# A change to a kernel

A Trainium2 kernel in raw Bass. Each change is traced through the code before it is run; then its result is given, and at the end why.

## The inputs

From the reference program:

~~~python
kernel_name = 'mk_flamingo_gated_d4_seqx_r8_b2e90d'
~~~

The reference program's inputs, by name, type and shape:

~~~text
x: float32 [8, 128, 128]
ctx_1024: float32 [8, 77, 128]
g_xattn: float32 [4]
g_ffn: float32 [4]
L0_xattn_W: float32 [128, 128]
L0_xattn_b: float32 [128]
L0_ffn_clip_x: float32 [1]
L0_ffn_clip_down: float32 [1]
L0_ffn_w_gate: float32 [352, 128]
L0_ffn_w_up: float32 [352, 128]
L0_ffn_w_down: float32 [128, 352]
L1_xattn_Wq: float32 [128, 128]
L1_xattn_bq: float32 [128]
L1_xattn_Wk: float32 [128, 128]
L1_xattn_bk: float32 [128]
L1_xattn_Wv: float32 [128, 128]
L1_xattn_bv: float32 [128]
L1_xattn_Wo: float32 [128, 128]
L1_xattn_bo: float32 [128]
L1_ffn_w_gate: float32 [512, 128]
L1_ffn_w_up: float32 [512, 128]
L1_ffn_w_down: float32 [128, 512]
L2_xattn_w_sim: float32 [384]
L2_xattn_b_sim: float32 [1]
L2_xattn_W_qv: float32 [512, 128]
L2_xattn_b_qv: float32 [128]
L2_ffn_w_gate: float32 [352, 128]
L2_ffn_w_up: float32 [352, 128]
L2_ffn_w_down: float32 [128, 352]
L3_xattn_w_q: float32 [128, 128]
L3_xattn_w_k: float32 [128, 128]
L3_xattn_w_v: float32 [128, 128]
L3_xattn_w_o: float32 [128, 128]
L3_ffn_W_in: float32 [128, 512]
L3_ffn_b_in: float32 [512]
L3_ffn_W_out: float32 [512, 128]
L3_ffn_b_out: float32 [128]
~~~

## The kernel

This version passes the check below. Parts that the changes do not touch are left out, as marked.

~~~python
from contextlib import ExitStack
import concourse.bass as bass
from concourse import mybir
F32 = mybir.dt.float32
BF16 = mybir.dt.bfloat16
ALU = mybir.AluOpType
ACT = mybir.ActivationFunctionType
AX = mybir.AxisListType
P = 128
B = 8
HB = B // 2
HT = HB * P
S = 77
I0 = 352
I0C = [128, 128, 96]
I1 = 512
ROUND = 12582912.0
# ... lines 18 to 36 left out
UPDATES = [2, 2, H1.units, B, 2, 2, H3.units, 2]
XR = [sum(UPDATES[:l]) for l in range(9)]
# ... lines 39 to 44 left out
def flamingo_stack(nc, x, ctx_in, g_xattn, g_ffn,
# ... lines 46 to 49 left out
    with ExitStack() as ctx:
        def sb(name, shape, dt=F32):
            return ctx.enter_context(nc.sbuf_tensor(name, shape, dt))
        def bank(name, shape=(P, 512), dt=F32):
# ... lines 54 to 76 left out
        SG = sb("SG", [P, 4096])
        H = sb("H", [P, 4096])
        HQ = sb("HQ", [P, 4096])
        HC = sb("HC", [P, 4096], BF16)
        ZC = HC[:, 0:B * P].rearrange("p (b d) -> p b d", b=B)
# ... lines 82 to 89 left out
        U0 = SG[0:S, 2432:2432 + B * P].rearrange("p (b d) -> p b d", b=B)
# ... lines 91 to 93 left out
        PR = SG[:, 1200:1200 + B * S].rearrange("p (b s) -> p b s", b=B)
        PN = SG[:, 1816:1816 + B * S].rearrange("p (b s) -> p b s", b=B)
        PT = HQ[0:S, 2816:2816 + B * P].rearrange("p (b t) -> p b t", b=B)
        WF0 = sb("WF0", [P, 6, P])
        WF0q = SG[:, 0:6 * P].rearrange("p (c d) -> p c d", c=6)
        WF0c = HC[:, 1024:1792].rearrange("p (c d) -> p c d", c=6)
# ... lines 100 to 103 left out
        WD0q = SG[:, 6 * P:6 * P + I0]
        WD0c = HC[:, 1792:2176]
        WD0T = sb("WD0T", [P, 3, P], BF16)
# ... lines 107 to 114 left out
        qs = sb("qs", [P, 4])
        qi = sb("qi", [P, 4])
# ... lines 117 to 143 left out
        QM = SG[:, :].rearrange("p (j b t) -> p j b t", j=4, b=B)
        SP = sb("SP", [P, 2, NCH * P])
        PTT = HQ[:, 0:2 * NCH * P].rearrange("p (u c t) -> p u c t", u=2, c=NCH)
# ... lines 147 to 151 left out
        WF1r = HQ
# ... lines 153 to 193 left out
        W2N, W2U, W2A = (H[:, k * NW2 * 16:(k + 1) * NW2 * 16] for k in range(3))
        F4N = HQ[:, 0:2 * W4]
        F4A = HQ[:, 2 * W4:4 * W4]
        F4T = HC[:, :].bitcast(F32)[:, 0:2 * W4]
        WF2Q = WF2[:, :, :].rearrange("p k s -> p (k s)")
        H2T = A2[:, :].rearrange("p (b c d) -> p b c d", b=B, c=3)
        H2P = [WF1[:, :, :].rearrange("p (b c) d -> p b (c d)", b=HB),
               SG[:, 0:HB * 384].rearrange("p (b d) -> p b d", b=HB)]
# ... lines 202 to 215 left out
        SBK = [bank(f"SBK{i}") for i in range(4)]
        TB = [bank(f"TB{i}") for i in range(2)]
        OB = [bank(f"OB{i}") for i in range(2)]
        TBb = [t[:, :].bitcast(BF16) for t in TB]
        OB1b = OB[1][:, :].bitcast(BF16)
        def signal(name):
            return ctx.enter_context(nc.semaphore(name))
# ... lines 223 to 248 left out
        s_f0_gs = signal("f0_gs")
        s_f0_o = signal("f0_o")
        s_f0_q = signal("f0_q")
        s_f1_cs = signal("f1_cs")
        s_f1_gs = signal("f1_gs")
        s_f1_o = signal("f1_o")
        s_f1_q = signal("f1_q")
        s_f2_o = signal("f2_o")
# ... lines 257 to 262 stand in the diff
        s_f4_r = signal("f4_r")
        s_g_bc = signal("g_bc")
        s_g_max = signal("g_max")
        s_g_pm = signal("g_pm")
        s_g_row = signal("g_row")
        s_gates_act = signal("gates_act")
        s_gelu = signal("gelu")
        s_gu = signal("gu")
        s_h1_code = signal("h1_code")
        s_h1t_psum = signal("h1t_psum")
# ... lines 273 to 278 stand in the diff
        s_hq_psum = signal("hq_psum")
        s_hqt = signal("hqt")
        s_kb1 = signal("kb1")
        s_kb3 = signal("kb3")
        s_kt = signal("kt")
        s_kt_psum = signal("kt_psum")
        s_ld_a0 = signal("ld_a0")
        s_ld_a1 = signal("ld_a1")
# ... lines 287 to 333 left out
        s_wf1_code = signal("wf1_code")
# ... lines 335 to 337 left out
        s_wf1t = signal("wf1t")
# ... lines 339 to 355 left out
        s_z_ready = signal("z_ready")
# ... lines 357 to 365 left out
        def _(eng):
# ... lines 367 to 428 left out
            for g in range(2):
                eng.wait_ge(s_x_ready, XR[7] + g + 1)
# ... lines 431 to 434 left out
        def _(eng):
            v = nc.gpsimd
            steps = [0]
            def step(ins):
                steps[0] += 1
                ins.then_inc(s_pool_step, 1)
            def settle():
                eng.wait_ge(s_pool_step, steps[0])
# ... lines 443 to 445 left out
            step(v.memset(rnd[:, :], ROUND))
# ... lines 447 to 452 left out
            def rsqrt(l, g):
                b = slice(g * HB, (g + 1) * HB)
                eng.wait_ge(s_ln_aggr, HB * (2 * l + g + 1))
                step(v.tensor_scalar(veps[:, b], meanvar[:, b, 1], EPS, None, ALU.add))
                settle()
                v.tensor_tensor(rstd[:, b], veps[:, b], minus_half[:, b], ALU.pow).then_inc(s_rstd, 1)
            def block_keys(hd, kt, kb, mask, name, after):
                eng.wait_ge(s_kt, after)
# ... lines 461 to 484 left out
            eng.wait_ge(s_x_ready, XR[2])
            v.tensor_tensor(blocks(W2N), WF2[:, :, :], spread(w2i), ALU.mult).then_inc(s_wf2_n, 1)
            eng.wait_ge(s_wf2_abs, 2)
            step(v.tensor_tensor(W2A, W2A, minus_rh[:, :].to_broadcast([P, NW2 * 16]), ALU.subtract))
            settle()
            step(v.tensor_tensor(W2U, W2A, W2N, ALU.add))
            settle()
            step(v.tensor_tensor(W2N, W2A, W2U, ALU.subtract))
# ... lines 493 to 500 left out
            for op in (ALU.add, ALU.subtract):
# ... lines 502 to 535 left out
            eng.wait_ge(s_x_ready, XR[7])
            eng.wait_ge(s_tbo, 1)
            v.tensor_tensor(XB[:, :, :], X[:, :, :],
                            tbo[:, :].unsqueeze(1).to_broadcast([P, B, P]), ALU.add).then_inc(s_xb, 1)
        @block.scalar
        def _(eng):
            act = nc.scalar.activation
            def evac(dst, src, name):
                act(dst, src, ACT.Copy).then_inc(name, 1)
# ... lines 545 to 550 left out
            for g in range(2):
                eng.wait_ge(s_tq_psum, g + 1)
                act(TQT[:, g * HB:(g + 1) * HB, :],
                    SBK[1 + g][:, 0:HB * S].rearrange("p (b s) -> p b s", s=S),
                    ACT.Identity, bias=b0col[:, 0:1]).then_inc(s_tqt, 1)
# ... lines 556 to 566 left out
            act(clip_e[:, :], clips[:, :], ACT.Exp, scale=-1.0).then_inc(s_gates_act, 1)
# ... lines 568 to 570 left out
            for g in range(2):
                eng.wait_ge(s_u0_psum, g + 1)
                evac(U0[:, g * HB:(g + 1) * HB, :], OB[g][0:S, :].rearrange("p (b d) -> p b d", d=P), s_u0)
            eng.wait_ge(s_w3t_psum, 1)
            evac(W3T[:, :, :], cols(TB[0]), s_w3t)
            for g, src in enumerate((TB[1], SBK[3])):
                eng.wait_ge(s_ct2_psum, g + 1)
                act(CR[:, g * HB:(g + 1) * HB, :],
                    src[0:1, 0:HB * S].rearrange("p (b s) -> p b s", s=S),
                    ACT.Identity, bias=bsim[0:1, 0:1]).then_inc(s_cr, 1)
# ... lines 581 to 587 left out
            for g in range(2):
                eng.wait_ge(s_a0_o, g + 1)
                act(half(TMP, g), cols(OB[g]), ACT.Relu).then_inc(s_a0_relu, 1)
# ... lines 591 to 597 left out
            evac(WD0T[:, 0:2, :], TBb[1][:, 0:2 * P].rearrange("p (c d) -> p c d", d=P), s_wf0t)
            evac(WD0T[0:96, 2, :], TBb[1][0:96, 2 * P:3 * P], s_wf0t)
            eng.wait_ge(s_wf0_psum, 3)
            evac(wd0row[:, :], SBK[3][:, 0:P], s_wf0t)
            for g in range(2):
                eng.wait_ge(s_kt_psum, g + 1)
                act(half(KT1, g), SBK[g][:, 0:HB * S].rearrange("p (b s) -> p b s", s=S),
                    ACT.Identity, bias=bk1[:, 0:1]).then_inc(s_kt, 1)
            eng.wait_ge(s_v_ones, 2)
            for g in range(2):
                eng.wait_ge(s_v_psum, g + 1)
                evac(V1[:, g * HB:(g + 1) * HB, :, 0:H1.e].rearrange("p b h e -> p (b h) e"),
                     OB[g][0:S, :].rearrange("p (k e) -> p k e", e=H1.e), s_v)
            act(bq1s[:, :], bq1[:, :], ACT.Copy, scale=float(H1.e) ** -0.5).then_inc(s_act_step, 1)
# ... lines 612 to 614 left out
            for k in range(3):
                act(WF1r[:, 512 * k:512 * (k + 1)], WF1[:, 4 * k:4 * k + 4, :].rearrange("p c d -> p (c d)"),
                    ACT.Copy, scale=wscale[:, k:k + 1], bias=ROUND).then_inc(s_wf1_sum, 1)
            nc.scalar.preload_act_table(ACT.Silu)
            for n in range(6):
                g, c = divmod(n, 3)
                r = I0C[c]
                if n == 0:
                    eng.wait_ge(s_f0_gs, 1)
                eng.wait_ge(s_gu, n + 1)
                act(SG[0:r, c * 1024 + g * HT:c * 1024 + (g + 1) * HT], SBK[2 * (n % 2)][0:r, :],
                    ACT.Silu, scale=gs0[0:r, c:c + 1]).then_inc(s_silu, 1)
            eng.wait_ge(s_wf1_round, 1)
            act(WF1c[:, :, :].rearrange("p c d -> p (c d)"), WF1r[:, 0:1536], ACT.Copy,
                bias=-ROUND).then_inc(s_wf1_code, 1)
# ... lines 630 to 635 stand in the diff
                     SBK[2 + g][0:S, :].rearrange("p (k e) -> p k e", e=H3.e), s_v)
            for k in range(3):
# ... lines 638 to 648 stand in the diff
                for g in range(2):
                    eng.wait_ge(s_qt_psum, 2 * (l // 4) + g + 1)
                    if qbias is not None:
                        eng.wait_ge(s_act_step, 1)
                        act(half(QT, g), cols(TB[g]), ACT.Identity, bias=qbias, scale=qscale).then_inc(s_qt, 1)
                    else:
                        act(half(QT, g), cols(TB[g]), ACT.Copy, scale=qscale).then_inc(s_qt, 1)
                if l == 2:
                    eng.wait_ge(s_wf2_n, 1)
                    act(W2A, W2N, ACT.Abs, scale=4194304.0).then_inc(s_wf2_abs, 1)
                    eng.wait_ge(s_wf2_abs, 1)
                    act(W2A, W2A, ACT.Relu, bias=minus_rh[:, 0:1]).then_inc(s_wf2_abs, 1)
                for k in range(hd.units + 2):
# ... lines 662 to 666 left out
                    if k >= 2:
                        eng.wait_ge(s_a_ot, n - 1)
                        src = OB[1][:, 0:hd.ub * P].rearrange("p (b d) -> p b d", d=P)
                        if obias is not None:
                            act(OT[:, 0:hd.ub, :], src, ACT.Identity, bias=obias).then_inc(s_a_ote, 1)
# ... lines 672 to 689 left out
            for g in range(2):
                eng.wait_ge(s_zc_psum, 2 + g + 1)
                evac(half(ZCT, g), TBb[g][:, 0:HT].rearrange("p (b d) -> p b d", d=P), s_zct)
            nc.scalar.preload_act_table(ACT.Silu)
            eng.wait_ge(s_f1_gs, 2)
            def silu1(batches):
                for b in batches:
                    eng.wait_ge(s_gu, 6 + b + 1)
                    act(SG[:, b * 512:(b + 1) * 512], SBK[2 * (b % 2)][:, :], ACT.Silu,
                        scale=gs1[:, b:b + 1]).then_inc(s_silu, 1)
            def scale1(pair):
                eng.wait_ge(s_f1_cs, pair + 1)
                for b in (2 * pair, 2 * pair + 1):
                    act(HQ[:, b * 512:(b + 1) * 512], H[:, b * 512:(b + 1) * 512], ACT.Copy,
                        scale=cs1[:, b:b + 1], bias=ROUND).then_inc(s_f1_q, 1)
# ... lines 705 to 720 left out
            for g in range(2):
                eng.wait_ge(s_hq_psum, g + 1)
                evac(half(HQT, g), cols(OB[g]), s_hqt)
            def f4_abs(n, nb):
                at = slice(n % 2 * W4, n % 2 * W4 + nb * 16)
                eng.wait_ge(s_f4_n, n + 1)
                act(F4A[:, at], F4N[:, at], ACT.Abs, scale=4194304.0).then_inc(s_f4_abs, 1)
            def silu2(batches):
                for b in batches:
                    eng.wait_ge(s_gu, 14 + b + 1)
                    act(SG[:, b * I0:(b + 1) * I0], SBK[2 * (b % 2)][:, 0:I0], ACT.Silu).then_inc(s_silu, 1)
# ... lines 732 to 747 left out
            f4_abs(5, NB4)
            h2_transposed(range(4, 8))
            nc.scalar.preload_act_table(ACT.Exp)
            attention(6, H3, float(H3.e) ** -0.5, None, None, H1.units)
            nc.scalar.preload_act_table(ACT.Gelu)
            eng.wait_ge(s_f3_gs, 1)
            for n in range(8):
                g, c = divmod(n, 4)
# ... lines 756 to 761 stand in the diff
            ts, tt, stt = v.tensor_scalar, v.tensor_tensor, v.scalar_tensor_tensor
            steps = [0]
            def step(ins):
                steps[0] += 1
                ins.then_inc(s_dve_step, 1)
                return steps[0]
            def settle():
                eng.wait_ge(s_dve_step, steps[0])
# ... lines 770 to 777 left out
            def stats_of(l, g, updates=None):
                if l == 0:
                    eng.wait_ge(s_ld_x[g], 16)
                else:
                    eng.wait_ge(s_x_ready, updates)
                for b in range(g * HB, (g + 1) * HB):
                    step(v.bn_stats(stats[:, b, :], X[:, b, :]))
                settle()
                for b in range(g * HB, (g + 1) * HB):
                    v.bn_aggr(meanvar[:, b, :], stats[:, b, :]).then_inc(s_ln_aggr, 1)
            def normalise(l, g):
                eng.wait_ge(s_rstd, 2 * l + g + 1)
                for b in range(g * HB, (g + 1) * HB):
                    ts(Z[:, b, :], X[:, b, :], meanvar[:, b, 0:1], rstd[:, b:b + 1],
                       ALU.subtract, ALU.mult).then_inc(s_z_ready, 1)
            def layernorm(l, stats=True):
                for g in range(2):
                    if stats:
                        stats_of(l, g, XR[l])
                for g in range(2):
                    normalise(l, g)
            def global_max(k, src, axis):
                absmax(pm[:, 0:1], src, axis).then_inc(s_g_pm, 1)
                eng.wait_ge(s_g_row, k + 1)
                v.tensor_reduce(gm[0:1, k:k + 1], OB[0][0:1, 0:P], AX.X, ALU.max).then_inc(s_g_max, 1)
# ... lines 803 to 807 left out
            step(v.memset(H[96:P, 2048:3072], 0.0))
# ... lines 809 to 812 left out
           mask[:, :], ident[:, :].rearrange("p (q h e) -> p h q e", q=4, e=hd.e), AX.XY, ALU.add).then_inc(s_hmasks, 1)
            step(v.tensor_reduce(qmask[:, :], ident[:, :].rearrange("p (j r) -> p j r", j=4), AX.X, ALU.add))
            def softmax_in(g, n):
# ... lines 816 to 818 left out
                tt(half(PR, g), cols(SBK[g], S),
                   mx[:, hb(g)].unsqueeze(2).to_broadcast([P, HB, S]), ALU.subtract).then_inc(s_s_sub, 1)
            def softmax_out(g, n):
                eng.wait_ge(s_s_exp, n)
                step(v.tensor_reduce(sm[:, hb(g)], half(PR, g), AX.X, ALU.add))
                settle()
                step(v.reciprocal(rc[:, hb(g)], sm[:, hb(g)]))
# ... lines 826 to 836 left out
            step(v.reciprocal(wf0i[:, :], wf0s[:, :]))
            step(v.reciprocal(wd0i[:, :], wd0s[:, :]))
# ... lines 839 to 842 left out
            ts(WF0c[:, :, :], WF0q[:, :, :], ROUND, ROUND, ALU.add, ALU.subtract).then_inc(s_wf0_code, 1)
            ts(WD0c[:, 0:I0], WD0q[:, :], ROUND, ROUND, ALU.add, ALU.subtract).then_inc(s_wf0_code, 1)
# ... lines 845 to 852 left out
            step(v.reciprocal(sig[:, :], clip_1[:, :]))
            eng.wait_ge(s_ld_a2, 64)
            eng.wait_ge(s_ct, 2)
            ts(R2T[:, :, :], CT[:, :, :], w3col[:, 2:3], w3col[:, 0:1], ALU.mult, ALU.add).then_inc(s_r2t, 1)
            eng.wait_ge(s_ld_f2, 80)
            step(absmax(w2a, WF2[:, :, :]))
            settle()
            step(ts(w2s, w2a, 1.0 / 6.0, 1e-12, ALU.mult, ALU.max))
            settle()
            ts(w2m, w2s, -1.0, None, ALU.mult).then_inc(s_wf2_scale, 1)
            v.reciprocal(w2i, w2s).then_inc(s_wf2_scale, 1)
            for g in range(2):
                eng.wait_ge(s_a0_relu, g + 1)
                stt(half(X, g), half(TMP, g), tg[:, 0:1], half(X, g), ALU.mult, ALU.add).then_inc(s_x_ready, 1)
            for g in range(2):
                stats_of(1, g, g + 1)
            eng.wait_ge(s_wf1_mean, 1)
            step(ts(wmean[:, :], SBK[2][:, 0:3], 1.0 / (I1 * P), 1e-5, ALU.mult, ALU.max))
            settle()
            v.reciprocal(wscale[:, :], wmean[:, :]).then_inc(s_wf1_scale, 1)
            layernorm(1, stats=False)
            eng.wait_ge(s_z_ready, 4 * HB)
            global_max(0, Z[:, :, :], AX.XY)
            step(ts(qs[:, 0:1], OB[0][:, P:P + 1], sig[:, 0:1], 1.0 / 127.0, ALU.mult, ALU.mult))
            settle()
            step(v.reciprocal(qi[:, 0:1], qs[:, 0:1]))
            ts(gs0[:, :], wf0s[:, :], qs[:, 0:1], None, ALU.mult).then_inc(s_f0_gs, 1)
            settle()
            for g in range(2):
                step(ts(half(TMP, g), half(Z, g), qi[:, 0:1], 127.0, ALU.mult, ALU.min))
            settle()
            for g in range(2):
                ts(half(ZQ, g), half(TMP, g), -128.0, ROUND, ALU.max, ALU.add).then_inc(s_z_q, 1)
            eng.wait_ge(s_wf1_sum, 6)
            ts(WF1r[:, 0:1536], WF1r[:, 0:1536], ROUND + 1.0, ROUND - 1.0, ALU.min, ALU.max).then_inc(s_wf1_round, 1)
            for g in range(2):
                eng.wait_ge(s_zc_psum, g + 1)
                ts(half(ZCT, g), cols(TB[g]), ROUND, None, ALU.subtract).then_inc(s_zct0, 1)
            for n in range(6):
                g, c = divmod(n, 3)
                r = I0C[c]
                at = slice(c * 1024 + g * HT, c * 1024 + (g + 1) * HT)
                eng.wait_ge(s_silu, n + 1)
                eng.wait_ge(s_f0_gs, 1)
                stt(H[0:r, at], SBK[2 * (n % 2) + 1][0:r, :], gs0[0:r, 3 + c:4 + c], SG[0:r, at],
                    ALU.mult, ALU.mult).then_inc(s_h_ready, 1)
                eng.wait_ge(s_h_ready, n + 1)
                step(absmax(hm[0:r, n:n + 1], H[0:r, at]))
            settle()
            global_max(1, hm[:, 0:6], AX.X)
            step(ts(qs[:, 1:2], OB[0][:, P:P + 1], sig[:, 1:2], 1.0 / 127.0, ALU.mult, ALU.mult))
            settle()
            step(v.reciprocal(qi[:, 1:2], qs[:, 1:2]))
            step(ts(hscale[:, 0:1], qs[:, 1:2], tg[:, 4:5], None, ALU.mult))
# ... lines 907 to 918 stand in the diff
                step(stt(half(TMP, g), cols(OB[g]), hscale[:, 0:1],
                         wd0row[:, :].unsqueeze(1).to_broadcast([P, HB, P]), ALU.mult, ALU.mult))
            settle()
            for g in range(2):
                tt(half(X, g), half(TMP, g), half(X, g), ALU.add).then_inc(s_x_ready, 1)
            def attention(l, hd, units_before):
                gate = l // 2
                for g in range(2):
                    eng.wait_ge(s_qt, 2 * (l // 4) + g + 1)
                    for j in range(4):
                        ts(QM[:, j, hb(g), :], half(QT, g), qmask[:, j:j + 1], None, ALU.mult).then_inc(s_qm, 1)
                def update(u):
                    n = units_before + u
                    eng.wait_ge(s_a_y, n + 1)
                    b = slice(u * hd.ub, (u + 1) * hd.ub)
                    stt(X[:, b, :], OB[1][:, 256:256 + hd.ub * P].rearrange("p (b d) -> p b d", d=P),
                        tg[:, gate:gate + 1], X[:, b, :], ALU.mult, ALU.add).then_inc(s_x_ready, 1)
                def divide(u):
                    n = units_before + u
                    eng.wait_ge(s_a_o, n + 1)
                    o = OB[0][:, 0:hd.ub * hd.out].rearrange("p (k e) -> p k e", e=hd.e + 1)
                    k = hd.ub * hd.n
                    step(v.reciprocal(rcu[:, 0:k], o[:, :, hd.e]))
# ... lines 942 to 946 left out
                def maxima_and_differences(u):
# ... lines 948 to 955 left out
                    def less(j, top_done):
                        eng.wait_ge(s_dve_step, top_done)
                        src = SBK[j][:, 0:4 * S].rearrange("p (b h s) -> p b h s", b=hd.ub, s=S)
                        most = mxu[:, 4 * (u % 2) + j, :].rearrange("p (b h) -> p b h", b=hd.ub)
                        tt(view[:, :, j * hd.cols:(j + 1) * hd.cols].rearrange("p b (h s) -> p b h s", s=S),
                           src, most.unsqueeze(3).to_broadcast([P, hd.ub, hd.per_quad, S]),
                           ALU.subtract).then_inc(s_a_sub, 1)
                    done = top(0)
                    for j in range(1, 4):
                        before, done = done, top(j)
                        less(j - 1, before)
                    less(3, done)
                for k in range(-1, hd.units + 2):
                    if k + 1 < hd.units:
                        maxima_and_differences(k + 1)
                    if 1 <= k <= hd.units:
                        divide(k - 1)
                    if k >= 2:
                        update(k - 2)
                        if (k - 1) * hd.ub == HB:
                            stats_of(l + 1, 0, XR[l] + k - 1)
                stats_of(l + 1, 1, XR[l + 1])
            for g in range(2):
                stats_of(2, g, XR[1] + g + 1)
            normalise(2, 0)
            normalise(2, 1)
            eng.wait_ge(s_winr, 1)
            step(absmax(wina[:, :], WINT[:, :, :]))
            eng.wait_ge(s_ld_f3, 112)
            step(absmax(wouta[:, :], WOUT[:, :, :]))
            settle()
            step(ts(wins[:, :], wina[:, :], 1e-8, 1.0 / 127.0, ALU.max, ALU.mult))
            step(ts(wouts[:, :], wouta[:, :], 1e-8, 1.0 / 127.0, ALU.max, ALU.mult))
            settle()
            v.reciprocal(wini[:, :], wins[:, :]).then_inc(s_win_scale, 1)
            v.reciprocal(wouti[:, :], wouts[:, :]).then_inc(s_win_scale, 1)
# ... lines 992 to 994 left out
            ts(tbo[:, :], OB[0][:, 0:P], tg[:, 7:8], None, ALU.mult).then_inc(s_tbo, 1)
            eng.wait_ge(s_z_ready, 8 * HB)
# ... lines 997 to 1001 left out
            step(v.reciprocal(qi1[:, :], qa1[:, :]))
# ... lines 1003 to 1009 left out
            for g in range(2):
                ts(half(ZC, g), half(ZQ, g), ROUND, ROUND, ALU.add, ALU.subtract).then_inc(s_z_q, 1)
            def inner1(b):
                eng.wait_ge(s_silu, 6 + b + 1)
                tt(H[:, b * 512:(b + 1) * 512], SBK[2 * (b % 2) + 1][:, :],
                   SG[:, b * 512:(b + 1) * 512], ALU.mult).then_inc(s_h_ready, 1)
            def top1(b):
                eng.wait_ge(s_h_ready, 6 + b + 1)
                return step(absmax(hm1[:, b:b + 1], H[:, b * 512:(b + 1) * 512]))
# ... lines 1019 to 1026 left out
            def inverse1(p, done):
                eng.wait_ge(s_dve_step, done)
                step(ts(co1[:, pair_of(p)], hr1[:, pair_of(p)], td1[:, 0:1], None, ALU.mult))
                return step(v.reciprocal(cr1[:, pair_of(p)], hr1[:, pair_of(p)]))
# ... lines 1031 to 1034 left out
            def codes1(b):
                eng.wait_ge(s_h1t_psum, b + 1)
                ts(HC[:, b * 512:(b + 1) * 512], TB[b % 2][:, :], ROUND, None, ALU.subtract).then_inc(s_h1_code, 1)
            def update1(g):
                for b in range(g * HB, (g + 1) * HB):
                    eng.wait_ge(s_f1_o, HB * (b // HB + 1))
                    stt(X[:, b, :], OB[b // HB][:, (b % HB) * P:(b % HB + 1) * P], co1[:, b:b + 1], X[:, b, :],
                        ALU.mult, ALU.add).then_inc(s_x_ready, 1)
# ... lines 1043 to 1069 left out
            stats_of(4, 0, XR[3] + HB)
# ... lines 1071 to 1074 left out
            stats_of(4, 1, XR[4])
# ... lines 1076 to 1083 left out
            ts(be[:, 0, :], TB[0][0:B, 0:P], bm[:, 0:1], None, ALU.subtract).then_inc(s_bt_sub, 1)
            eng.wait_ge(s_bt_exp, 1)
            step(v.reciprocal(bm[:, 2:3], bm[:, 1:2]))
# ... lines 1087 to 1095 left out
            for b in range(B):
                stt(WAD[:, b, :], WQV[:, 3, :], hcT[:, b:b + 1], WQV[:, 0, :], ALU.mult, ALU.add).then_inc(s_wad, 1)
# ... lines 1098 to 1100 left out
            def fp4_numbers(n, src, nb):
# ... lines 1102 to 1110 left out
                step(v.reciprocal(f4i[:, at], f4s[:, at]))
# ... lines 1112 to 1114 left out
            def fp4_round(n, nb):
                at = slice(n % 2 * W4, n % 2 * W4 + nb * 16)
                eng.wait_ge(s_f4_abs, n + 1)
                step(stt(F4T[:, at], F4A[:, at], ROUND_HALVES, F4N[:, at], ALU.max, ALU.add))
                settle()
                stt(F4N[:, at], F4A[:, at], ROUND_HALVES, F4T[:, at], ALU.max, ALU.subtract).then_inc(s_f4_r, 1)
            def fp4_z(g):
                eng.wait_ge(s_z_ready, 10 * HB + HB * (g + 1))
                fp4_numbers(g, half(Z, g).rearrange("p b (k s) -> p (b k) s", s=16), HB * P // 16)
            def inner2(b):
                eng.wait_ge(s_silu, 14 + b + 1)
                tt(H[:, b * I0:(b + 1) * I0], SBK[2 * (b % 2) + 1][:, 0:I0], SG[:, b * I0:(b + 1) * I0],
                   ALU.mult).then_inc(s_h_ready, 1)
            def fp4_inner(q):
                eng.wait_ge(s_h_ready, 14 + 2 * q + 2)
                fp4_numbers(2 + q, H[:, 2 * q * I0:(2 * q + 2) * I0].rearrange("p (k s) -> p k s", s=16), NB4)
            for g in range(2):
                eng.wait_ge(s_a2_y, g + 1)
                stt(half(X, g), cols(SBK[g]), tg[:, 2:3], half(X, g), ALU.mult, ALU.add).then_inc(s_x_ready, 1)
                stats_of(5, g, XR[4] + g + 1)
# ... lines 1135 to 1152 left out
            for g in range(2):
                eng.wait_ge(s_f2_o, g + 1)
                stt(half(X, g), cols(OB[g]), tg[:, 6:7], half(X, g), ALU.mult, ALU.add).then_inc(s_x_ready, 1)
                stats_of(6, g, XR[5] + g + 1)
# ... lines 1157 to 1159 left out
            eng.wait_ge(s_z_ready, 16 * HB)
            global_max(2, Z[:, :, :], AX.XY)
            step(ts(qs[:, 2:3], OB[0][:, P:P + 1], 1e-8, 1.0 / 32767.0, ALU.max, ALU.mult))
            settle()
            step(v.reciprocal(qi[:, 2:3], qs[:, 2:3]))
            ts(gs3[:, :], wins[:, :], qs[:, 2:3], None, ALU.mult).then_inc(s_f3_gs, 1)
            settle()
            for g in range(2):
                ts(half(ZQ, g), half(Z, g), qi[:, 2:3], ROUND, ALU.mult, ALU.add).then_inc(s_z_q, 1)
            for g in range(2):
                eng.wait_ge(s_zc_psum, 4 + g + 1)
                ts(half(ZT, g), cols(TB[g]), ROUND, None, ALU.subtract).then_inc(s_zct3, 1)
            for n in range(8):
                g, c = divmod(n, 4)
                eng.wait_ge(s_gelu, n + 1)
                step(absmax(hm[:, n:n + 1], H[:, c * 1024 + g * HT:c * 1024 + (g + 1) * HT]))
            settle()
# ... lines 1177 to 1190 stand in the diff
                stt(half(TMP, g), cols(OB[g]), hscale[:, 1:2], half(XB, g), ALU.mult, ALU.add).then_inc(s_x_ready, 1)
        @block.tensor
        def _(eng):
            mm = nc.tensor.matmul
            tr = nc.tensor.transpose
            def half(t, g):
                return t[:, g * HB:(g + 1) * HB, :]
            def halves(g):
                return [(i, g * HB + i) for i in range(HB)]
            def keep_busy(n, bank_):
                for _ in range(n):
                    mm(bank_[:, :], identb[:, :], identb[:, :].unsqueeze(1).to_broadcast([P, 4, P]),
                       start=True, stop=True)
            eng.wait_ge(s_consts, 1)
            keep_busy(7, OB[0])
            eng.wait_ge(s_ld_ctx, 16)
            for g in range(2):
                for i, b in halves(g):
# ... lines 1209 to 1213 left out
            for g in range(2):
                eng.wait_ge(s_ct, g + 1)
                mm(SBK[1 + g][:, 0:HB * S], W0T[:, :], half(CT, g).rearrange("p b s -> p (b s)"),
                   start=True, stop=True).then_inc(s_tq_psum, 1)
            def transpose_z(l, g, n, src=None, name=s_z_ready, sig=s_zt_psum):
                eng.wait_ge(name, n)
                for i, b in halves(g):
# ... lines 1221 to 1225 left out
            for g in range(2):
                eng.wait_ge(s_zt, g + 1)
                for i, b in halves(g):
                    last = mm(SBK[g][:, i * S:(i + 1) * S], ZT[:, b, :], TQT[:, b, :], start=True, stop=True)
                last.then_inc(s_scores, 1)
            for g in range(2):
                for i, b in halves(g):
                    o = OB[g][0:S, i * P:(i + 1) * P]
                    mm(o, CT[:, b, :], W0T[:, :], start=True, stop=False)
                    last = mm(o, ones[0:1, 0:S], b0row[:, :], start=False, stop=True)
# ... lines 1236 to 1242 left out
            for g, dst in enumerate((TB[1], SBK[3])):
                mm(dst[0:1, 0:HB * S], w3col[:, 1:2], half(CT, g).rearrange("p b s -> p (b s)"),
                   start=True, stop=True).then_inc(s_ct2_psum, 1)
            def transpose_p(g, n):
                eng.wait_ge(s_s_norm, n)
                for i, b in halves(g):
                    last = tr(SBK[2 + g][0:S, i * P:(i + 1) * P], PN[:, b, :], ident[:, :])
                last.then_inc(s_pt_psum, 1)
# ... lines 1251 to 1254 left out
            for g in range(2):
                eng.wait_ge(s_pt, g + 1)
                for i, b in halves(g):
                    last = mm(OB[g][:, i * P:(i + 1) * P], PT[:, b, :], U0[:, b, :], start=True, stop=True)
# ... lines 1259 to 1261 left out
            mm(SBK[2][:, 0:3], ones[:, :], wsum[:, :], start=True, stop=True).then_inc(s_wf1_mean, 1)
# ... lines 1263 to 1268 left out
            for c in range(3):
                r = I0C[c]
# ... lines 1271 to 1273 left out
            mm(SBK[3][:, 0:P], ones[:, :], diag[:, :], start=True, stop=True).then_inc(s_wf0_psum, 1)
            def keys_values(wk, wv, banks):
                for g in range(2):
                    mm(SBK[g][:, 0:HB * S], wk, half(CT, g).rearrange("p b s -> p (b s)"),
                       start=True, stop=True).then_inc(s_kt_psum, 1)
                for g in range(2):
                    for i, b in halves(g):
                        last = mm(banks[g][0:S, i * P:(i + 1) * P], CT[:, b, :], wv, start=True, stop=True)
# ... lines 1282 to 1285 left out
            keys_values(WK1[:, :], WV1[:, :], OB)
# ... lines 1287 to 1291 left out
            def global_max(k):
                eng.wait_ge(s_g_pm, k + 1)
                tr(OB[0][0:1, 0:P], pm[:, 0:1], ident[:, :]).then_inc(s_g_row, 1)
                eng.wait_ge(s_g_max, k + 1)
                mm(OB[0][:, P:P + 1], ones[0:1, :], gm[0:1, k:k + 1], start=True, stop=True).then_inc(s_g_bc, 1)
            eng.wait_ge(s_v, 2)
            eng.wait_ge(s_kt, 2)
            keep_busy(4, SBK[0])
            global_max(0)
            keep_busy(4, SBK[0])
# ... lines 1302 to 1304 left out
            eng.wait_ge(s_kt, 2)
            eng.wait_ge(s_winr, 1)
            for n in range(6):
                g, c = divmod(n, 3)
                r = I0C[c]
                if c == 0:
                    eng.wait_ge(s_zct0, g + 1)
                if n == 1:
                    eng.wait_ge(s_wf0t, 4)
                if n >= 2:
                    eng.wait_ge(s_h_ready, n - 1)
                rhs = half(ZCT, g).rearrange("p b t -> p (b t)")
                mm(SBK[2 * (n % 2)][0:r, :], WF0T[:, c, 0:r], rhs, start=True, stop=True)
                mm(SBK[2 * (n % 2) + 1][0:r, :], WF0T[:, 3 + c, 0:r], rhs, start=True, stop=True).then_inc(s_gu, 1)
# ... lines 1319 to 1324 stand in the diff
                if k == 2:
                    eng.wait_ge(s_wf1t, 1)
# ... lines 1327 to 1343 stand in the diff
                    transpose_z(l, g, HB * (2 * l + g + 1))
                for g in range(2):
                    eng.wait_ge(s_zt, ZTN[l] + g + 1)
                    mm(TB[g][:, :], wq, half(ZT, g).rearrange("p b t -> p (b t)"), start=True, stop=True).then_inc(s_qt_psum, 1)
                eng.wait_ge(kname, B)
                qn = 2 * (l // 4)
                def scores(u):
                    n = units_before + u
                    for j in range(4):
                        eng.wait_ge(s_qm, 4 * (qn + (u * hd.ub) // HB) + j + 1)
                        if u > 0:
                            eng.wait_ge(s_a_sub, 4 * (n - 1) + j + 1)
                        for i in range(hd.ub):
                            b = u * hd.ub + i
                            last = mm(SBK[j][:, i * hd.cols:(i + 1) * hd.cols], QM[:, j, b, :],
# ... lines 1359 to 1372 left out
                def apply_values(u):
# ... lines 1374 to 1379 left out
                    for i in range(hd.ub):
                        for c in range(hd.ch):
# ... lines 1382 to 1384 left out
                            last = mm(OB[0][:, at:at + k], PTT[:, u % 2, i * hd.ch + c, :],
# ... lines 1386 to 1388 left out
                def transpose_heads(u):
# ... lines 1390 to 1392 left out
                    for i in range(hd.ub):
                        last = tr(OB[1][:, i * P:(i + 1) * P], ON[:, i, :], ident[:, :])
                    last.then_inc(s_a_ot, 1)
                def output(u):
                    eng.wait_ge(s_a_ote, units_before + u + 1)
                    for i in range(hd.ub):
                        o = OB[1][:, 256 + i * P:256 + (i + 1) * P]
                        last = mm(o, OT[:, i, :], wo, start=True, stop=bo is None)
                        if bo is not None:
                            last = mm(o, ones[0:1, :], bo, start=False, stop=True)
                    last.then_inc(s_a_y, 1)
                scores(0)
                for k in range(hd.units + 2):
                    if k + 1 < hd.units:
                        scores(k + 1)
                    if k >= hd.units:
                        keep_busy(2, SBK[0])
                    if k >= 2:
                        transpose_heads(k - 2)
                    if k >= hd.units:
                        keep_busy(2, SBK[0])
# ... lines 1414 to 1419 left out
            attention(2, H1, WQ1[:, :], WO1[:, :], bo1[:, :], KB1, None, s_kb1, VC1, s_vc1_placed, 16 * N_PLACE1,
                      0, XR[2])
# ... lines 1422 to 1427 left out
            for c in range(3):
                r = I0C[c]
                last = tr(SBK[2][0:r, c * P:(c + 1) * P], WF2Q[:, (6 + c) * P:(6 + c) * P + r], ident[:, :])
            last.then_inc(s_wf2_psum, 1)
            eng.wait_ge(s_win_code, 1)
            for c in range(4):
                last = tr(SBK[3][:, c * P:(c + 1) * P], WIN[:, c, :], ident[:, :])
            last.then_inc(s_win_psum, 1)
            eng.wait_ge(s_a_on, H1.units)
            mm(OB[0][:, 0:P], ones[0:1, :], bout[:, :], start=True, stop=True).then_inc(s_tbo_psum, 1)
            eng.wait_ge(s_x_ready, XR[3])
            keep_busy(8, OB[1])
            for g in range(2):
                eng.wait_ge(s_z_q, 2 + g + 1)
                for i, b in halves(g):
                    last = tr(TBb[g][:, i * P:(i + 1) * P], ZC[:, b, :], identb[:, :])
                last.then_inc(s_zc_psum, 1)
            eng.wait_ge(s_wf1t, 3)
            eng.wait_ge(s_wf2t, 4)
            eng.wait_ge(s_wint, 1)
            def gate_up1(batches):
                for b in batches:
# ... lines 1450 to 1453 left out
                    mm(SBK[2 * (b % 2)][:, :], ZCT[:, b, :], WF1T[:, 0:4, :].rearrange("p c d -> p (c d)"),
                       start=True, stop=True)
                    mm(SBK[2 * (b % 2) + 1][:, :], ZCT[:, b, :], WF1T[:, 4:8, :].rearrange("p c d -> p (c d)"),
                       start=True, stop=True).then_inc(s_gu, 1)
            def transpose_h1(batches):
                for b in batches:
# ... lines 1460 to 1462 left out
                    for c in range(4):
                        last = tr(TB[b % 2][:, c * P:(c + 1) * P], HQ[:, b * 512 + c * P:b * 512 + (c + 1) * P],
                                  ident[:, :])
                    last.then_inc(s_h1t_psum, 1)
            def down1(batches):
                for b in batches:
                    if b == 0:
                        eng.wait_ge(s_tbo, 1)
                    if b == HB:
                        eng.wait_ge(s_x_ready, XR[3])
                    eng.wait_ge(s_h1_code, b + 1)
                    for c in range(4):
                        last = mm(OB[b // HB][:, (b % HB) * P:(b % HB + 1) * P],
                                  HC[:, b * 512 + c * P:b * 512 + (c + 1) * P], WF1T[:, 8 + c, :],
                                  start=(c == 0), stop=(c == 3))
                    last.then_inc(s_f1_o, 1)
            gate_up1(range(0, 6))
            transpose_h1(range(0, 2))
            gate_up1(range(6, 8))
            for p in range(1, 4):
# ... lines 1483 to 1489 stand in the diff
                transpose_z(4, g, HB * (8 + g + 1))
                keep_busy(2, SBK[3])
                eng.wait_ge(s_zt, ZTN[4] + g + 1)
                mm(SBK[g][:, 0:HB * S], ones[0:1, :], CR[0:1, g * HB:(g + 1) * HB, :].rearrange("p b s -> p (b s)"),
                   start=True, stop=False)
# ... lines 1495 to 1507 stand in the diff
            for g in range(2):
                transpose_p(g, 2 + g + 1)
            for g in range(2):
                eng.wait_ge(s_pt, 2 + g + 1)
                for i, b in halves(g):
                    last = mm(OB[g][:, i * P:(i + 1) * P], C[:, b, :], PT[:, b, :], start=True, stop=True)
                last.then_inc(s_hq_psum, 1)
            eng.wait_ge(s_ld_qv, 32)
            eng.wait_ge(s_wad, B)
            for g in range(2):
                eng.wait_ge(s_zht, g + 1)
                for i, b in halves(g):
                    o = SBK[g][:, i * P:(i + 1) * P]
                    mm(o, ZT[:, b, :], WAD[:, b, :], start=True, stop=False)
                    mm(o, HQT[:, b, :], WQV[:, 1, :], start=False, stop=False)
# ... lines 1523 to 1529 stand in the diff
                if b % HB == 0:
                    eng.wait_ge(s_zt, ZTN[5] + b // HB + 1)
                if b == 0:
                    eng.wait_ge(s_x_ready, XR[5])
                if b >= 2:
                    eng.wait_ge(s_h_ready, 14 + b - 1)
                mm(SBK[2 * (b % 2)][:, 0:2 * P], ZT[:, b, :], WF2T[:, 0:2, :].rearrange("p c d -> p (c d)"),
                   start=True, stop=True)
                mm(SBK[2 * (b % 2)][:, 2 * P:I0], ZT[:, b, :], WF2T[:, 2, 0:96], start=True, stop=True)
# ... lines 1539 to 1545 stand in the diff
                    last = mm(OB[b // HB][:, (b % HB) * P:(b % HB + 1) * P], H2T[:, b, c, :], WD2T[:, c, :],
                              start=(c == 0), stop=(c == 2))
                if b % HB == HB - 1:
                    last.then_inc(s_f2_o, 1)
            for b in range(B):
                eng.wait_ge(s_f4_done, 2 + b // 2 + 1)
                if b % HB == 0:
                    eng.wait_ge(s_pads, 3 + b // HB)
# ... lines 1554 to 1556 left out
                    eng.wait_ge(s_zt, ZTN[5] + 2)
                for c in range(3):
                    last = tr(TB[b % 2][:, c * P:(c + 1) * P], H2P[b // HB][:, b % HB, c * P:(c + 1) * P], ident[:, :])
                last.then_inc(s_h2t_psum, 1)
                if b >= 1:
                    down2(b - 1)
            down2(B - 1)
            attention(6, H3, W3T[:, 0, :], W3T[:, 3, :], None, KB3, None, s_kb3, VC3, s_vc3_placed, 16 * N_PLACE3,
# ... lines 1565 to 1573 stand in the diff
                g, c = divmod(n, 4)
                if c == 0:
                    eng.wait_ge(s_zct3, g + 1)
                if n >= 4:
                    eng.wait_ge(s_gelu, n - 3)
                mm(SBK[n % 4][:, :], WINT[:, c, :], half(ZT, g).rearrange("p b t -> p (b t)"),
                   start=True, stop=True).then_inc(s_gu, 1)
            eng.wait_ge(s_gelu, 8)
            keep_busy(2, SBK[0])
            global_max(3)
            keep_busy(12, SBK[0])
            eng.wait_ge(s_x_ready, XR[7])
            for g in range(2):
                eng.wait_ge(s_f3_code, g + 1)
                for i, b in halves(g):
                    for c in range(4):
                        last = mm(OB[g][:, i * P:(i + 1) * P], HQ[:, c * 1024 + b * P:c * 1024 + (b + 1) * P],
# ... lines 1591 to 1612 left out
~~~

## The check

Each version is built for the chip and then run in the instruction-level simulator with its race detector on. The run must end, and the outputs must be finite and agree with the reference within bounds. A version can fail by a data race, a semaphore race, a deadlock, NaN or inf, wrong values, a read of memory that it has not written, or a refusal by the build. The simulator fills memory that was never written with NaN and refuses most reads of bytes that still belong to an earlier tile.

## Change 1, to the kernel above

~~~diff
--- before.py
+++ after.py
@@ -257,6 +257,8 @@
         s_f3_code = signal("f3_code")
         s_f3_gs = signal("f3_gs")
         s_f3_o = signal("f3_o")
+        s_f3_q = signal("f3_q")
+        s_f3_qi = signal("f3_qi")
         s_f4_abs = signal("f4_abs")
         s_f4_done = signal("f4_done")
         s_f4_n = signal("f4_n")
@@ -273,6 +275,7 @@
         s_h2t = signal("h2t")
         s_h2t_psum = signal("h2t_psum")
         s_h_code = signal("h_code")
+        s_h_code_b = signal("h_code_b")
         s_h_ready = signal("h_ready")
         s_hc_psum = signal("hc_psum")
         s_hmasks = signal("hmasks")
@@ -630,6 +633,10 @@
             for g in range(2):
                 eng.wait_ge(s_kt_psum, g + 3)
                 evac(half(KT3, g), SBK[g][:, 0:HB * S].rearrange("p (b s) -> p b s", s=S), s_kt)
+            eng.wait_ge(s_f0_q, 1)
+            act(HC[:, 0:3072].rearrange("p (c t) -> p c t", c=3)[:, :, 0:HT],
+                HQ[:, 0:3072].rearrange("p (c t) -> p c t", c=3)[:, :, 0:HT],
+                ACT.Copy, bias=-ROUND).then_inc(s_h_code, 1)
             for g in range(2):
                 eng.wait_ge(s_v_psum, g + 3)
                 evac(V3[:, g * HB:(g + 1) * HB, :, 0:H3.e].rearrange("p b h e -> p (b h) e"),
@@ -638,11 +645,6 @@
                 eng.wait_ge(s_wf1_psum, k + 1)
                 evac(WF1T[:, 4 * k:4 * k + 4, :],
                      TBb[k % 2][:, 0:HT].rearrange("p (b d) -> p b d", d=P), s_wf1t)
-            for g in range(2):
-                eng.wait_ge(s_f0_q, g + 1)
-                hv = HQ[:, 0:3072].rearrange("p (c t) -> p c t", c=3)[:, :, g * HT:(g + 1) * HT]
-                cv = HC[:, 0:3072].rearrange("p (c t) -> p c t", c=3)[:, :, g * HT:(g + 1) * HT]
-                act(cv, hv, ACT.Copy, bias=-ROUND).then_inc(s_h_code, 1)
             def attention(l, hd, qscale, qbias, obias, units_before):
                 for g in range(2):
                     z_transposed(l, g)
@@ -756,6 +758,10 @@
                 eng.wait_ge(s_gu, 22 + n + 1)
                 act(H[:, c * 1024 + g * HT:c * 1024 + (g + 1) * HT], SBK[n % 4][:, :], ACT.Gelu,
                     scale=gs3[:, c:c + 1], bias=bin3[:, c:c + 1]).then_inc(s_gelu, 1)
+            eng.wait_ge(s_f3_qi, 1)
+            act(SG[:, :].rearrange("p (c t) -> p c t", c=4)[:, :, HT:2 * HT],
+                H[:, :].rearrange("p (c t) -> p c t", c=4)[:, :, HT:2 * HT],
+                ACT.Copy, scale=qi[:, 3:4], bias=ROUND).then_inc(s_f3_q, 1)
         @block.vector
         def _(eng):
             v = nc.vector
@@ -907,12 +913,13 @@
             settle()
             def h3(t, g, n=3):
                 return t[:, 0:n * 1024].rearrange("p (c t) -> p c t", c=n)[:, :, g * HT:(g + 1) * HT]
+            eng.wait_ge(s_wf1_code, 1)
             for g in range(2):
                 step(ts(h3(SG, g), h3(H, g), qi[:, 1:2], 127.0, ALU.mult, ALU.min))
-            settle()
-            eng.wait_ge(s_wf1_code, 1)
-            for g in range(2):
+                settle()
                 ts(h3(HQ, g), h3(SG, g), -128.0, ROUND, ALU.max, ALU.add).then_inc(s_f0_q, 1)
+            eng.wait_ge(s_f0_q, 2)
+            ts(h3(HC, 1), h3(HQ, 1), ROUND, None, ALU.subtract).then_inc(s_h_code_b, 1)
             eng.wait_ge(s_wf0t, 4)
             for g in range(2):
                 eng.wait_ge(s_f0_o, g + 1)
@@ -1177,14 +1184,14 @@
             global_max(3, hm[:, :], AX.X)
             step(ts(qs[:, 3:4], OB[0][:, P:P + 1], 1e-8, 1.0 / 32767.0, ALU.max, ALU.mult))
             settle()
-            step(v.reciprocal(qi[:, 3:4], qs[:, 3:4]))
+            v.reciprocal(qi[:, 3:4], qs[:, 3:4]).then_inc(s_f3_qi, 1)
             step(ts(hscale[:, 1:2], qs[:, 3:4], tg[:, 7:8], None, ALU.mult))
-            settle()
-            for g in range(2):
-                step(ts(h3(SG, g, 4), h3(H, g, 4), qi[:, 3:4], ROUND, ALU.mult, ALU.add))
-            settle()
-            for g in range(2):
-                ts(h3(HQ, g, 4), h3(SG, g, 4), ROUND, None, ALU.subtract).then_inc(s_f3_code, 1)
+            eng.wait_ge(s_f3_qi, 1)
+            step(ts(h3(SG, 0, 4), h3(H, 0, 4), qi[:, 3:4], ROUND, ALU.mult, ALU.add))
+            settle()
+            ts(h3(HQ, 0, 4), h3(SG, 0, 4), ROUND, None, ALU.subtract).then_inc(s_f3_code, 1)
+            eng.wait_ge(s_f3_q, 1)
+            ts(h3(HQ, 1, 4), h3(SG, 1, 4), ROUND, None, ALU.subtract).then_inc(s_f3_code, 1)
             eng.wait_ge(s_xb, 1)
             for g in range(2):
                 eng.wait_ge(s_f3_o, g + 1)
@@ -1319,6 +1326,15 @@
             global_max(1)
             eng.wait_ge(s_h_ready, 6)
             keys_values(W3T[:, 1, :], W3T[:, 2, :], SBK[2:4])
+            for g in range(2):
+                eng.wait_ge((s_h_code, s_h_code_b)[g], 1)
+                for i, b in halves(g):
+                    for c in range(3):
+                        r = I0C[c]
+                        last = mm(OB[g][:, i * P:(i + 1) * P],
+                                  HC[0:r, c * 1024 + b * P:c * 1024 + (b + 1) * P], WD0T[0:r, c, :],
+                                  start=(c == 0), stop=(c == 2))
+                last.then_inc(s_f0_o, 1)
             eng.wait_ge(s_wf1_code, 1)
             eng.wait_ge(s_zct0, 2)
             for k in range(3):
@@ -1327,17 +1343,6 @@
                 for c in range(4):
                     last = tr(TBb[k % 2][:, c * P:(c + 1) * P], WF1c[:, 4 * k + c, :], identb[:, :])
                 last.then_inc(s_wf1_psum, 1)
-            eng.wait_ge(s_kt, 4)
-            keep_busy(0, SBK[0])
-            for g in range(2):
-                eng.wait_ge(s_h_code, g + 1)
-                for i, b in halves(g):
-                    for c in range(3):
-                        r = I0C[c]
-                        last = mm(OB[g][:, i * P:(i + 1) * P],
-                                  HC[0:r, c * 1024 + b * P:c * 1024 + (b + 1) * P], WD0T[0:r, c, :],
-                                  start=(c == 0), stop=(c == 2))
-                last.then_inc(s_f0_o, 1)
             def attention(l, hd, wq, wo, bo, kb, kbn, kname, vc, vname, vcount, units_before, x_before):
                 keep_busy(16, SBK[3])
                 for g in range(2):
@@ -1483,7 +1488,7 @@
                 down1(range(2 * p - 2, 2 * p))
                 transpose_h1(range(2 * p, 2 * p + 2))
             down1(range(6, 8))
-            keep_busy(14, SBK[3])
+            keep_busy(1, SBK[3])
             eng.wait_ge(s_cr, 2)
             eng.wait_ge(s_r2t, 1)
             for g in range(2):
@@ -1495,13 +1500,11 @@
                 for i, b in halves(g):
                     last = mm(SBK[g][:, i * S:(i + 1) * S], ZT[:, b, :], R2T[:, b, :], start=False, stop=(i == 3))
                 last.then_inc(s_scores, 1)
-                keep_busy(2, SBK[3])
             eng.wait_ge(s_mx_ready, 1)
             tr(TB[0][0:B, 0:P], mxc[:, :], ident[:, :]).then_inc(s_bt_row, 1)
             eng.wait_ge(s_bt_norm, 1)
             tr(TB[1][:, 0:B], bt[:, :], ident[0:B, 0:B]).then_inc(s_bt_col, 1)
             eng.wait_ge(s_ba, 1)
-            keep_busy(0, SBK[3])
             for b in range(B):
                 last = mm(TB[0][:, b:b + 1], Z[:, b, :], ba[:, b:b + 1], start=True, stop=True)
             last.then_inc(s_hc_psum, 1)
@@ -1523,7 +1526,8 @@
                     mm(o, ZHT[:, b, :], WQV[:, 2, :], start=False, stop=False)
                     last = mm(o, ones[0:1, :], bqv[0:1, 0, :], start=False, stop=True)
                 last.then_inc(s_a2_y, 1)
-            keep_busy(30, OB[0])
+            eng.wait_ge(s_z_ready, 11 * HB)
+            keep_busy(34, OB[0])
             for g in range(2):
                 transpose_z(5, g, 1 + g, ZQ, s_f4_done)
             for b in range(B):
@@ -1539,7 +1543,6 @@
                 mm(SBK[2 * (b % 2) + 1][:, 0:2 * P], ZT[:, b, :], WF2T[:, 3:5, :].rearrange("p c d -> p (c d)"),
                    start=True, stop=True)
                 mm(SBK[2 * (b % 2) + 1][:, 2 * P:I0], ZT[:, b, :], WF2T[:, 5, 0:96], start=True, stop=True).then_inc(s_gu, 1)
-            keep_busy(2, OB[0])
             def down2(b):
                 eng.wait_ge(s_h2t, b + 1)
                 for c in range(3):
@@ -1565,9 +1568,9 @@
                       H1.units, XR[6])
             eng.wait_ge(s_a_sub, 4 * (H1.units + H3.units))
             eng.wait_ge(s_a_on, H1.units + H3.units)
-            keep_busy(16, SBK[0])
+            keep_busy(20, SBK[0])
             global_max(2)
-            keep_busy(6, SBK[0])
+            keep_busy(2, SBK[0])
             for g in range(2):
                 transpose_z(7, g, 4 + g + 1, ZQ, s_z_q, s_zc_psum)
             for n in range(8):
~~~

### Trace

1. Hunks in order.
 - New semaphores `s_f3_q`, `s_f3_qi`, `s_h_code_b`.
 - Scalar: the two-trip `s_h_code` loop after the WF1T evacuations goes. One `act` on the g=0 columns of HQ into HC now stands before the V3 evacuation.
 - Scalar tail: new `act` from H to SG, g=1 columns, scaled by `qi[:, 3:4]`, raises `s_f3_q`.
 - Vector FFN0: `s_wf1_code` wait moved up, `settle()` per half, HC half 1 written here, raises `s_h_code_b`.
 - Vector FFN3: half 0 quantised here, half 1 read from the scalar engine's SG.
 - Tensor: FFN0 down products (OB) moved ahead of the WF1 transposes (TBb). `s_kt` 4 wait removed, `s_h_code` 2 wait replaced.
 - Tensor: `keep_busy` counts on SBK[3], OB[0], SBK[0] change, and an `s_z_ready` wait of 11*HB is added.

2. FFN0 quantisation, g=0: SG columns 0:512, 1024:1536, 2048:2560 are written by a `step`, settled, then HQ at the same columns. HQ aliases WF1r, whose reader is the scalar WF1c `act`. The moved `eng.wait_ge(s_wf1_code, 1)` precedes both HQ writes. For g=1 the SG write is disjoint from the SG read of g=0. Closed.

3. Does the HC write hit WF0c (1024:1792) or WD0c (1792:2176) while the tensor engine still reads them? Tensor waits `s_wf0t` 4 at n=1, so the transposes of those codes were evacuated. Vector passed `s_silu` 6, hence `s_gu` 6. The scalar write follows `s_f0_q` 1. Both writers are ordered. Half 1 reads HQ after `eng.wait_ge(s_f0_q, 2)`, which only both vector increments can meet. The two HC writers touch disjoint columns.

4. Deadlock around the moved scalar wait: scalar issues KT3 evacuations, then waits `s_f0_q` 1. Vector needs `s_wf1_code` (raised earlier by scalar) and `global_max(1)` (tensor, before `keys_values`). Tensor then waits `s_h_code` 1, raised without V3. No cycle in the printed lines.

5. FFN0 products write OB[0] and OB[1]. The last OB[0] reader is the vector `step(ts(qs[:, 1:2], OB[0][:, P:P + 1]...))`, settled before `s_f0_q`, hence before `s_h_code`. OB[1] was read by the V1 evacuation, covered by `s_v` 2. WD0T is covered by `s_wf0t` 4. The sources are HC halves 0 and 1, each waited for under its own name. Good.

6. The removed `s_kt` 4 wait protected SBK[0] and SBK[1] against KT3 reads. Scalar raises `s_h_code` after those reads, and the Trainium skill's PSUM page calls the scalar queue strict FIFO. Later tensor writes follow `s_h_code` 1. SBK[2] and SBK[3] hold V3, read by scalar after `s_h_code`. `attention` opens with `keep_busy(16, SBK[3])`. Before it, the k=2 transpose waits `s_wf1t` 1, raised after both V3 evacuations in scalar order. That closes as well.

7. TB banks, by hand. Tensor k=0 writes TB[0], k=1 writes TB[1], k=2 waits `s_wf1t` 1 and writes TB[0]. Scalar reads TB[0] (`s_wf1t` 1), TB[1] (2), TB[0] (3). What holds the next tensor write of TB[0] behind read 3, and of TB[1] behind read 2? Previously tensor next waited `s_h_code` 1 and 2, raised by scalar acts after all three WF1T evacuations. The first of those waits now stands before the transposes, the second is replaced there by `s_h_code_b` 1, and `s_h_code` is raised before the evacuations. After k=2 the tensor queue goes directly to `attention(2, ...)`: `keep_busy(16, SBK[3])`, then `transpose_z(2, g, ...)`. The `s_wf1t` 3 wait stands only ahead of `gate_up1`.

8. Which bank does `transpose_z` write? It has no bank parameter. Its call for layer 7 is followed by the vector read `cols(TB[g])` under `s_zc_psum`, so its destination is TB[g]. Its body is partly left out, but its one printed wait is `eng.wait_ge(name, n)`, here `s_z_ready` 20 for g=0 and 24 for g=1.

9. Does `s_z_ready` 20 carry the evacuations indirectly? Its increments are from `normalise(2, 0)` on vector, which depends on `s_f0_o` (tensor, before the WF1 transposes), on X, and on `s_rstd` 5 from gpsimd. Vector's printed waits in that stretch, its own `settle()` waits apart, are `s_wf0t`, `s_f0_o`, `s_x_ready` and `s_rstd`. None follows `s_wf1t` 2 or 3. The gpsimd wait printed for keys is `s_kt`, also before these evacuations. Some gpsimd lines are left out, yet WF1T is consumed by tensor only. Thus the scalar read of TB[0] at k=2 and the tensor write of TB[0] in `transpose_z(2, 0)` have no order, and neither have TB[1] read k=1 and `transpose_z(2, 1)`. The `s_zt` wait, which would follow all evacuations, comes after these writes.

10. FFN3: scalar waits `s_f3_qi` 1, raised by the reciprocal after `s_gelu` 8 and `global_max(3)`, so its own H writes are complete and `qi` exists. SG's last readers, the QM products, precede that on tensor. Vector reads SG half 1 after `s_f3_q` 1. `hscale` is settled with the SG step. An affine Copy with pointer scale and ROUND bias is already used for WF1r. No fault.

11. `keep_busy` changes: the added wait `s_z_ready` 44 needs `normalise(5, 0)`, fed by `s_a2_y` already issued for both halves. The removed busy calls carry no waits. The removed `keep_busy(0, ...)` did nothing.

12. Weighing: everything closes except TB[0] and TB[1] at the start of `attention(2)`. In time the evacuations probably finish first, so values would likely be right, but no semaphore orders the pair and a race detector should report it. The left-out gpsimd lines are the only remaining route to an order. Forecast: a data race on the TB banks between scalar evacuation and tensor transpose.

Verdict before the run: it fails with a data race (chance of passing: 21 in 100).

### Result

The version failed with a data race.

~~~text
PsumBankConflict: PSUM bank conflict (core 0): PE WRITE(TB0) and the earlier Activation READ(TB0) both use PSUM bank 4, partitions 0-31, and nothing orders them: the earlier instruction is Activation instruction #51 and engine PE is only synchronized with Activation instructions through #49.
Prior Instruction I-389 : ACT Activation wait:S[wf1_psum]>=3 out=[dt.bfloat16@WF1T_set+1024:[[1536, 128], [1, 512]]] in=[dt.bfloat16@TB0_set:[[1024, 128], [1, 512]], 0, 1, 0] func=ActivationFunctionType.Copy  update:S[wf1t]++1
Current Instruction I-1942 :  PE Matmult wait:S[z_ready]>=20 out=[dt.float32@TB0_set:[[512, 128], [1, 128]]] in=[dt.float32@ident_set:[[128, 128], [1, 128]], dt.float32@Z_set:[[1024, 128], [1, 128]]] start_tensor_calc=True stop_tensor_calc=True is_transpose=True tile_size=(128, 128) tile_position=(0, 0) 
~~~

## Trying a fix

Steps 7 to 9 found this fault: Activation #51 is the third WF1T evacuation, I-389 reading TB0, while PE is synchronized only through #49, `s_wf1t` 1. A wait for `s_wf1t` 3 before `attention` orders both TB0 and TB1 and keeps the new order.

~~~diff
--- before.py
+++ after.py
@@ -1344,4 +1344,5 @@
                     last = tr(TBb[k % 2][:, c * P:(c + 1) * P], WF1c[:, 4 * k + c, :], identb[:, :])
                 last.then_inc(s_wf1_psum, 1)
+            eng.wait_ge(s_wf1t, 3)
             def attention(l, hd, wq, wo, bo, kb, kbn, kname, vc, vname, vcount, units_before, x_before):
                 keep_busy(16, SBK[3])
~~~

The three increments of `s_wf1t` follow the reads of TB0, TB1 and TB0, so both transposes come after them. The scalar queue needs only the V3 products and the WF1 transposes, all issued before the new wait, so no cycle appears. The risk is a later conflict that this one hid, chiefly in the FFN3 split or through a left-out alias. The printed orders there hold, so a pass is likely. Chance of passing: 85 in 100.

The patched version passed the check.

The run confirms that the wait orders the TB banks and that no second fault hid behind them; the patched version was not run on a chip. It cures the fault, but standing before `keep_busy(16, SBK[3])` it also holds those products, which do not touch the TB banks, behind the last evacuations. The try's "needs only" leaves out `eng.wait_ge(s_f0_q, 1)`, which scalar has already passed once tensor has passed `s_h_code` 1.

## Why change 1 failed

Two engines' accesses to one PSUM bank in the same 32-partition quadrant, reads included, need an order; the rule comes from the message and from the Trainium skill's PSUM page. Before the change, tensor waited for both `s_h_code` counts after the WF1 transposes, and scalar raised them after all three WF1T evacuations. By that page a chip does not arbitrate: an overlap raises a collision and reads can be wrong. Whether timing would bring them together is not run.

The trace in hindsight. The forecast was right, and steps 7 to 9 decided it. The message settles step 8's inference about the destination of `transpose_z` and step 9's doubt about left-out gpsimd lines, since it finds nothing that orders the pair. Step 9's second pair, TB[1] with the k=1 evacuation, is likely but not named by the message; the patched version covers it with the same wait. Step 12's "In time the evacuations probably finish first" is a guess that no run shows. Its "the only remaining route" is false: the left-out lines of `transpose_z` could have held a wait as well, and only the message shows that nothing there orders the pair.

To carry over. When a wait, or the increment that meets it, is moved past accesses to a PSUM bank, check whether it also ordered a later access by another engine to the same bank and quadrant, and recount what the remaining waits cover.
